# A change to a kernel

A Trainium2 kernel in raw Bass. Each change is traced through the code before it is run; then its result is given, and at the end why.

## The kernel

This version passes the check below. Parts that the changes do not touch are left out, as marked.

~~~python
from contextlib import ExitStack
import concourse.bass as bass
from concourse import mybir
ALU = mybir.AluOpType
ACT = mybir.ActivationFunctionType
F32 = mybir.dt.float32
F16 = mybir.dt.float16
I32 = mybir.dt.int32
U32 = mybir.dt.uint32
AX = mybir.AxisListType
RMAX = bass.bass_isa.ReduceOp.max
P = 128
# ... lines 13 to 15 left out
LN_SCALE = 2.0 ** 10
# ... lines 17 to 21 left out
class Steps:
    def __init__(self, eng, sem, call, per, start=0):
        self.eng, self.sem, self.per, self.n = eng, sem, per, 0
        self.base = call * per + start
    def step(self, instruction):
        instruction.then_inc(self.sem, 1)
        self.n += 1
        assert self.n <= self.per
    def wait(self):
        self.eng.wait_ge(self.sem, self.base + self.n)
    def link(self, instruction):
        self.step(instruction)
        self.wait()
def apart(eng, passed):
    eng.sem_inc(passed, 1)
# ... lines 37 to 42 left out
    def take(shape, dtype, at=None):
        n = 1
        for s in shape:
            n *= s
        words = n * (2 if dtype == F16 else 4) // 4
        a = off[0] if at is None else at
        if at is None:
            off[0] += words
        assert a + words <= arena.shape[1], (a + words, arena.shape)
        v = arena[:, a:a + words]
        if dtype != F32:
            v = v.bitcast(dtype)
        names = "abcdef"[:len(shape)]
        if len(shape) > 1:
            v = v.rearrange(f"p ({' '.join(names)}) -> p {' '.join(names)}",
                            **{names[i]: shape[i] for i in range(1, len(shape))})
        return v
    return take, off
class ExpertWeights:
    CH = 8
    SK = 6
    def __init__(self, nc, st, arena, at, w1, b1, w2):
        def sem(name):
            return st.enter_context(nc.semaphore(name))
        self.w1, self.b1, self.w2 = w1, b1, w2
        self.E, self.D, self.F = E, D, F = w1.shape
        self.KD, self.KF = D // P, F // P
        take, _ = cutter(arena[:, at:])
# ... lines 71 to 78 left out
        self.b1_loaded, self.b1_turned, self.en_made, self.init = (
            sem(s) for s in ("b1_loaded", "b1_turned", "en_made", "init3"))
# ... lines 81 to 83 left out
        self.pool_passed = sem("pool_passed_w")
    def load(self, sp, e, second):
        D, F, KF = self.D, self.F, self.KF
# ... lines 87 to 95 left out
    def reduce_max(self, pool, u):
        pool.wait_ge(self.mx_step, 5 * (u + 1))
        apart(pool, self.pool_passed)
        pool.partition_all_reduce(self.mw, self.mw, P, RMAX).then_inc(self.mx_all, 1)
    def max_part(self, dve, u, c):
        dve.wait_ge(self.raw_loaded[c], 16 * (u + 1))
        n = self.KD * self.F // 4
        s = Steps(dve, self.mx_step, u, 5)
        s.n = c
        s.step(dve.tensor_reduce(self.mw4[:, c:c + 1], self.raw[:, c * n:(c + 1) * n], AX.X, ALU.max,
                                 apply_absolute_value=True))
        if c == 3:
            s.wait()
            s.step(dve.tensor_reduce(self.mw, self.mw4, AX.X, ALU.max))
    def scales(self, dve, u, second):
        s = Steps(dve, self.s_step, u, self.SK)
        mw, wp2, hp2, hb = self.mw, self.wp2, self.hp2, self.hb
        dve.wait_ge(self.mx_all, u + 1)
        s.link(dve.tensor_scalar(mw, mw, TINY, None, ALU.max))
        s.link(dve.tensor_scalar(wp2.bitcast(I32), mw.bitcast(I32), EXPONENT, None, ALU.bitwise_and))
        if second:
            s.step(dve.tensor_scalar(self.s2.bitcast(I32), wp2.bitcast(I32), -1, float((254 + TOP) << 23),
                                     ALU.mult, ALU.add))
            s.link(dve.tensor_scalar(self.inv2, wp2, hp2[:, 0:1], 2.0 ** (-2 * TOP), ALU.mult, ALU.mult))
            s.n += 2
            dve.sem_inc(self.s_step, 2)
        else:
            s.step(dve.tensor_scalar(self.s1.bitcast(I32), wp2.bitcast(I32), -1, float((254 + TOP) << 23),
                                     ALU.mult, ALU.add))
            s.link(dve.scalar_tensor_tensor(out=hb, in0=mw, scalar=float(self.D), in1=self.mb, op0=ALU.mult,
                                            op1=ALU.add))
            s.link(dve.tensor_scalar(hp2.bitcast(I32), hb.bitcast(I32), EXPONENT, None, ALU.bitwise_and))
            dve.tensor_scalar(self.inv1, wp2, 2.0 ** -TOP / LN_SCALE, None, ALU.mult)
            s.link(dve.tensor_scalar(self.sh.bitcast(I32), hp2.bitcast(I32), -1, float((254 + TOP) << 23),
                                     ALU.mult, ALU.add))
    def split(self, second):
        return (self.w2s, self.s2) if second else (self.w1s, self.s1)
    def high_part(self, act, u, c, second):
        n = self.KD * self.F // self.CH
        w, sc = self.split(second)
        if c == 0:
            act.wait_ge(self.s_step, self.SK * u + 3)
        act.mul(w[:, 0, c * n:(c + 1) * n], self.raw[:, c * n:(c + 1) * n], sc[:, 0:1]).then_inc(self.s_hi, 1)
    def low_part(self, dve, u, c, second):
        n = self.KD * self.F // self.CH
        w, sc = self.split(second)
        dve.wait_ge(self.s_hi, self.CH * u + c + 1)
        dve.scalar_tensor_tensor(out=w[:, 1, c * n:(c + 1) * n], in0=self.raw[:, c * n:(c + 1) * n],
                                 scalar=sc[:, 0:1], in1=w[:, 0, c * n:(c + 1) * n], op0=ALU.mult,
                                 op1=ALU.subtract).then_inc(self.s_lo, 1)
class MergeOperands:
    def __init__(self, nc, st, arena, at, NB, w_qv, b_qv, g_x, g_f, w_r, b_r, hc):
        def sem(name):
            return st.enter_context(nc.semaphore(name))
        self.w_qv, self.b_qv, self.g_x, self.g_f, self.w_r, self.b_r, self.hc = w_qv, b_qv, g_x, g_f, w_r, b_r, hc
        self.D = D = w_qv.shape[1]
        self.KD = KD = D // P
        self.FT = FT = 3 * KD
        E = w_r.shape[1]
        take, off = cutter(arena)
        self.Wt = take([FT, 2, D], F16)
        late = take([2 * KD, D], F32)
        self.ft, self.x2 = [None] * 2, [None] * 2
# ... lines 159 to 166 left out
        take, _ = cutter(arena[:, at:])
        self.bqb, self.brb = take([D], F32), take([E], F32)
# ... lines 169 to 172 left out
        self.cY, self.cR, self.tx, self.tf, self.rw = (take([1], F32) for _ in range(5))
# ... lines 174 to 180 left out
        self.x_loaded = [sem("x2_loaded_0"), sem("x2_loaded_1")]
        self.y_done = sem("y_done")
# ... lines 183 to 211 left out
    def reduce_max(self, pool):
        pool.wait_ge(self.mx_router, 1)
        pool.wait_ge(self.mx_done, 4)
        pool.partition_all_reduce(self.mx, self.mx, P, RMAX).then_inc(self.mx_all, 1)
    def scales(self, dve):
        mx, t1, u, up2, sig, sc3 = self.mx, self.t1, self.u, self.up2, self.sig, self.sc3
        cinv = self.hc["ctx_inv"]
        dve.wait_ge(self.mx_all, 1)
        s = Steps(dve, self.prep, 0, 40)
        s.link(dve.scalar_tensor_tensor(out=t1[:, 0:1], in0=mx[:, 3:4], scalar=32.0, in1=mx[:, 0:1],
                                        op0=ALU.mult, op1=ALU.add))
        s.link(dve.tensor_scalar(t1[:, 0:1], t1[:, 0:1], 1 / LN_SCALE, TINY, ALU.mult, ALU.max))
        s.link(dve.scalar_tensor_tensor(out=t1[:, 1:2], in0=mx[:, 2:3], scalar=32.0, in1=mx[:, 1:2],
                                        op0=ALU.mult, op1=ALU.max))
        s.link(dve.scalar_tensor_tensor(out=u, in0=t1[:, 1:2], scalar=cinv, in1=t1[:, 0:1],
                                        op0=ALU.mult, op1=ALU.max))
        s.link(dve.tensor_scalar(up2.bitcast(I32), u.bitcast(I32), EXPONENT, None, ALU.bitwise_and))
        s.link(dve.tensor_scalar(sig.bitcast(I32), up2.bitcast(I32), -1, float((254 + TOP) << 23),
                                 ALU.mult, ALU.add))
        s.step(dve.tensor_scalar(sc3[:, 0:1], sig, 1 / LN_SCALE, None, ALU.mult))
        s.step(dve.tensor_scalar(sc3[:, 1:2], sig, cinv, None, ALU.mult))
        s.step(dve.tensor_scalar(sc3[:, 2:3], sig, cinv, 32.0, ALU.mult, ALU.mult))
        self.scaled = self.steps = s.n
# ... lines 235 to 244 left out
        s.step(dve.scalar_tensor_tensor(out=wrs[:, :, 1, :], in0=wr, scalar=rsc[:, 0:1], in1=wrs[:, :, 0, :],
                                        op0=ALU.mult, op1=ALU.subtract))
# ... lines 247 to 258 left out
        s.step(dve.scalar_tensor_tensor(out=self.W[0][:, k, :], in0=self.W[3][:, k, :],
                                        scalar=self.hcn[:, k:k + 1], in1=self.W[0][:, k, :], op0=ALU.mult,
                                        op1=ALU.add))
# ... lines 262 to 276 left out
    def merge(self, pe, q, out):
        pe.wait_ge(self.f_loaded[0], 16)
        for n, k in enumerate(self.ORDER):
            pe.wait_ge(self.w_lo, n + 1)
            for s, r in ((0, 0), (0, 1), (1, 0)):
                mm = pe.matmul(out[:, q, :], self.ft[0][:, k // self.KD, s, k % self.KD, q * P:(q + 1) * P],
                               self.Wt[:, k, r, :], start=(n + s + r == 0), stop=(n == self.FT - 1 and s == 1))
        mm.then_inc(self.y_done, 1)
# ... lines 285 to 290 left out
def attention(nc, st, ps, arena, cst, x, ctx, w_sim, b_sim, feats, rows, hc_out, mg):
    D = x.shape[1]
    KD = D // P
    NI, J = x.shape[0], ctx.shape[0]
    IB = 256
    NB = NI // IB
    QT = IB // P
    U = NI // P
    JT = -(-J // P)
    FT = mg.FT
    JR = J - (JT - 1) * P
    TC = 4
    CW = TC * P
    NC = -(-J // CW)
# ... lines 305 to 307 left out
    LAST = NC - 1
# ... lines 309 to 312 left out
    take, off = cutter(arena)
# ... lines 314 to 322 left out
    S = take([2, J + -J % 4], F32)
# ... lines 324 to 328 left out
    PT = take([LAST, 2 * TC, P], F16)
# ... lines 330 to 339 left out
    ew, ewt = take([U], F32), take([QT], F32)
# ... lines 341 to 347 left out
    stats, mv, sd, rs = take([QT, 6], F32), take([QT, 2], F32), take([QT], F32), take([QT], F32)
    gtop, ngt, f, fw = (take([1], F32) for _ in range(4))
    lneps, warm = take([1], F32), take([1], F32)
    ident, identf, onesf = cst["ident"], cst["identf"], cst["onesf"]
# ... lines 352 to 359 left out
    psY_first = ps[:, 2:4, :]
    psX, psH = ps[:, 0, 0:P], ps[:, 1, 0:KD + 1]
    def sem(name):
        return st.enter_context(nc.semaphore(name))
# ... lines 364 to 371 left out
    x_loaded, ln_step, ln_sd, ln_hi, ln_lo, e_out = (sem(s) for s in ("x_loaded", "ln_step", "ln_sd", "ln_hi", "ln_lo",
# ... lines 373 to 376 left out
    qk_done, scores_ready, max_done, m_step, exp_done, hi_done, p_ready, l_step, av_done = (
        sem(s) for s in ("qk_done", "scores_ready", "max_done", "m_step", "exp_done", "hi_done", "p_ready",
                         "l_step", "av_done"))
# ... lines 380 to 385 left out
    sp_passed, dve_passed = sem("sp_passed"), sem("dve_passed")
    mg.f_lo, mg.f_all = f_lo, 2 * U
    LK, EK = 3 * QT + 1, QT + 1
    RK, MK, GK, HK = 3, 2, 4, 7
# ... lines 390 to 396 left out
    def sync(sp):
# ... lines 398 to 449 left out
        def body(b, first=False, last=False, norms=True, loads=True, piece=None, early=False):
# ... lines 451 to 518 left out
        body(1, first=True, piece=(0, 1))
# ... lines 520 to 524 left out
        body(NB, last=True, norms=False, loads=False)
# ... lines 526 to 543 left out
    def vector(dve):
        def norm_stats(b):
# ... lines 546 to 549 left out
            s.wait()
# ... lines 551 to 561 left out
        def norm_lo(b):
            for q in range(QT):
                dve.wait_ge(ln_hi, QT * b + q + 1)
                dve.tensor_tensor(eh[:, q, 1, :], xrow(b, q), eh[:, q, 0, :], ALU.subtract).then_inc(ln_lo, 1)
        def norm_weight(b):
            s = Steps(dve, ew_step, b, EK)
            dve.wait_ge(ln_step, LK * (b + 1))
            for q in range(QT):
                if q:
                    s.wait()
# ... lines 572 to 578 left out
            s.wait()
            s.step(dve.tensor_scalar(ew[:, bass.ds(b * QT, QT)], ewt, 1 / LN_SCALE, bs[:, 0:1], ALU.mult, ALU.add))
        def query_rows(u, b, q, row, at):
            s = Steps(dve, row_step, u, RK, at)
            if not isinstance(u, int) or u:
                s.wait()
# ... lines 585 to 589 left out
        def query_lo(u, q, row):
            dve.wait_ge(row_hi, u + 1)
            dve.tensor_tensor(qh[:, q, 1, :], row, qh[:, q, 0, :], ALU.subtract).then_inc(row_step, 1)
# ... lines 593 to 626 left out
        def turned(j):
            dve.wait_ge(ct_done, j + 1)
            dve.tensor_copy(ctxT[:, :, j * P:(j + 1) * P], psT[j % 2]).then_inc(ct_out[j % 2], 1)
        def tail_low():
            low = slice(COPIES[1], COPIES[1] + JR)
            dve.wait_ge(ct_turned[LAST], 32)
# ... lines 633 to 641 left out
        def low(u, par, c):
            dve.wait_ge(hi_done, NC * u + c + 1)
# ... lines 644 to 648 left out
            else:
                dve.scalar_tensor_tensor(out=stl[:, 1, :], in0=p[:, 0:P], scalar=pscale[:, c:c + 1],
                                         in1=stl[:, 0, :], op0=ALU.mult, op1=ALU.subtract)
                dve.scalar_tensor_tensor(out=stl[:, 2, COPIES[2]:COPIES[2] + JR], in0=p[:, P:P + JR],
                                         scalar=pscale[:, c:c + 1], in1=stl[:, 2, 0:JR], op0=ALU.mult,
                                         op1=ALU.subtract).then_inc(p_ready, 1)
# ... lines 655 to 659 left out
        def pool_top(u, b, par):
            s = Steps(dve, hc_step, u, HK)
            if not isinstance(u, int) or u:
                s.wait()
# ... lines 664 to 683 left out
        def output_lows(u, q):
            for n, v in enumerate((hq, ehs)):
                dve.wait_ge(f_hi, 2 * u + n + 1)
                dve.tensor_tensor(feat[:, q, n, 1, :], v, feat[:, q, n, 0, :], ALU.subtract).then_inc(f_lo, 1)
        def half(b, i, first=False, last=False, norms=True):
            u = 2 * b + i
            par, old = i, 1 - i
# ... lines 691 to 764 left out
        s.link(dve.tensor_reduce(wmx, w23b, AX.X, ALU.max, apply_absolute_value=True))
        s.link(dve.scalar_tensor_tensor(out=bound, in0=wmx[:, 1:2], scalar=32.0, in1=wmx[:, 0:1],
                                        op0=ALU.mult, op1=ALU.add))
# ... lines 768 to 776 left out
        dve.tensor_copy(ident, identf).then_inc(eye, 1)
# ... lines 778 to 842 left out
        half(1, 0, first=True)
        half(1, 1, first=True)
# ... lines 845 to 857 left out
    def scalar(act):
# ... lines 859 to 867 left out
        def split_high(p):
# ... lines 869 to 871 left out
            act.activation(ctxN[:, 2 * p:2 * p + 2, 0, :], raw[:, 2 * p:2 * p + 2, :], ACT.Identity,
                           bias=zero[:, 0:1], scale=gscale[:, 2 * p // TC:2 * p // TC + 1]).then_inc(c_hi, 1)
        def query_high(u, q, row, ready):
# ... lines 875 to 877 left out
            act.copy(qh[:, q, 0, :], row).then_inc(row_hi, 1)
# ... lines 879 to 882 left out
        def norm_hi(b):
            if not isinstance(b, int) or b:
                act.wait_ge(e_out, 16 * b)
            for q in range(QT):
                act.wait_ge(ln_step, LK * b + 2 * QT + 2 + q)
                act.copy(eh[:, q, 0, :], xrow(b, q)).then_inc(ln_hi, 1)
        def scores(n, bank, par, c, freed=None):
# ... lines 890 to 893 left out
            act.activation(slot(par, c), psS[bank][:, 0:w], ACT.Identity, bias=zero[:, 0:1],
                           scale=sinv[:, c:c + 1]).then_inc(scores_ready, 1)
        def probabilities(u, par, c):
# ... lines 897 to 911 left out
            if c < LAST:
                act.activation(stage[:, c % 2, 0, :], p, ACT.Identity, bias=zero[:, 0:1], scale=pscale[:, c:c + 1])\
                   .then_inc(hi_done, 1)
            else:
                act.activation(stl[:, 0, :], p[:, 0:P], ACT.Identity, bias=zero[:, 0:1], scale=pscale[:, c:c + 1])
                to = stl[:, 2, 0:2 * 32].rearrange("p (r c) -> p r c", c=32)[:, :, 0:JR]
                act.activation(to, p[:, None, P:P + JR].broadcast_to([P, 2, JR]), ACT.Identity, bias=zero[:, 0:1],
                               scale=pscale[:, c:c + 1]).then_inc(hi_done, 1)
        def pool_weight(u):
            act.wait_ge(hc_step, HK * u + 3)
            act.activation(rw, tz, ACT.Exp, bias=npool[:, 0:1]).then_inc(hc_w, 1)
        def output_highs(u, q):
            for n, v in enumerate((hq, ehs)):
# ... lines 925 to 927 left out
                act.copy(feat[:, q, n, 0, :], v).then_inc(f_hi, 1)
        def half(b, i, first=False, last=False, norms=True):
            u = 2 * b + i
            par, old = i, 1 - i
# ... lines 932 to 953 left out
        def total_weight():
            act.wait_ge(hc_all, 2)
            act.activation(f, tz[:, 0:1], ACT.Exp, bias=ngt[:, 0:1]).then_inc(f_ready, 1)
        act.wait_ge(made, 4)
        act.activation(warm, zero, ACT.Sqrt, bias=lneps[:, 0:1], scale=1.0)
# ... lines 959 to 972 left out
        act.copy(qT[:, 0], psQ).then_inc(q0_ready, 1)
# ... lines 974 to 1010 left out
        half(1, 0, first=True)
        half(1, 1, first=True)
# ... lines 1013 to 1024 left out
    def tensor(pe):
# ... lines 1026 to 1059 left out
        def products(u, q, c, first=False):
# ... lines 1061 to 1064 left out
            for j in range(a, z):
# ... lines 1066 to 1068 left out
                for s, r in ((0, 0), (0, 1), (1, 0)):
                    turned = PT[:, c, s * TC + j - a, :] if c < LAST else PTl[:, s, :]
                    mm = pe.matmul(psO[q], turned, ctxN[:, j, r, :], start=(j + s + r == 0), stop=False)
            mm.then_inc(av_done, 1)
        def half(b, i, first=False, last=False):
# ... lines 1074 to 1128 left out
        half(1, 0, first=True)
        half(1, 1, first=True)
# ... lines 1131 to 1140 left out
def merge_and_route(nc, st, ps, arena, cst, x, feats, rows, x1_out, mg, ew):
    D = x.shape[1]
    KD = D // P
    NI = x.shape[0]
    IB = 256
    NB, QT = NI // IB, IB // P
    E = ew.E
    CAP = rows.shape[0] // E
# ... lines 1149 to 1166 stand in the diff
    lsum, lr = take([QT], F32), take([QT], F32)
    g2 = take([QT, 2], F32)
    m8, ix = take([QT, 8], F32), take([QT, 8], U32)
    ixf, ixc = take([2, QT], F32), take([2, QT], F32)
    oh = take([2, QT, E], F32)
    mask = take([QT, E], F16)
# ... lines 1173 to 1179 stand in the diff
    ident = cst["ident"]
    bqb, brb, wrs, cY, cR, tf = mg.bqb, mg.brb, mg.wrs, mg.cY, mg.cR, mg.tf
    psY, psY_first = [ps[:, 0:2, :], ps[:, 6:8, :]], ps[:, 2:4, :]
    psR = [ps[:, n, :].bitcast(F16).rearrange("p (c i) -> p c i", i=P) for n in (2, 5)]
# ... lines 1184 to 1186 left out
    def sem(name):
        return st.enter_context(nc.semaphore(name))
    made, start = sem("made2"), sem("start")
    f_loaded, x_loaded = mg.f_loaded, mg.x_loaded
    x_stored = [sem("x1_stored_0"), sem("x1_stored_1")]
    y_done = mg.y_done
# ... lines 1193 to 1202 stand in the diff
    RQ1, RQ = 9, 9 + 21
# ... lines 1204 to 1210 stand in the diff
            sp.wait_ge(x_stored[v], 16 * (n + 1))
            apart(sp, sp_passed)
        ew.load(sp, 0, False)
        with sp.Fori(0, NB // 2 - 1) as n:
            for v in range(2):
                sp.wait_ge(y_done, QT * (2 * n + v + 1))
                apart(sp, sp_passed)
                mg.load_feats(sp, feats, 2 * n + v + 2, v)
                store(2 * n + v, v, n)
                sp.wait_ge(y_step, YK * (2 * n + v + 1))
# ... lines 1221 to 1227 stand in the diff
    def gpsimd(pool):
        pool.wait_ge(mg.f_lo, mg.f_all)
        pool.memset(lneps, LN_EPS / LN_SCALE ** 2).then_inc(made, 1)
        pool.memset(trif, 1.0).then_inc(made, 1)
        pool.iota(tok, pattern=[[P, NI // P]], base=0, channel_multiplier=1).then_inc(made, 1)
        pool.iota(iota8, pattern=[[1, E]], base=0, channel_multiplier=0,
                  allow_small_or_imprecise_dtypes=True).then_inc(made, 1)
# ... lines 1235 to 1297 stand in the diff
            n = qs.stop - qs.start
            dve.wait_ge(logits, ready)
            s.link(dve.scalar_tensor_tensor(out=lg[:, qs], in0=psG[:, qs], scalar=cR[:, 0:1], in1=bcast(brb, n),
                                            op0=ALU.mult, op1=ALU.add))
            apart(dve, dve_passed)
            for q in range(qs.start, qs.stop):
                s.step(dve.max(m8[:, q, :], lg[:, q, :]))
            s.wait()
# ... lines 1306 to 1309 left out
            s.step(dve.tensor_tensor(lgx[:, qs, E:E + 2], m8[:, qs, 0:2], spread(m8[:, qs, 0], 2), ALU.subtract))
            s.wait()
            s.link(dve.tensor_copy(ixf[:, :, qs], ix[:, qs, 0:2].rearrange("p q k -> p k q")))
            for k in range(2):
                s.step(dve.tensor_tensor(oh[:, k, qs], bcast(iota8, n), spread(ixf[:, k, qs], E), ALU.is_equal))
# ... lines 1315 to 1323 stand in the diff
            s.link(dve.reciprocal(lr[:, qs], lsum[:, qs]))
# ... lines 1325 to 1332 stand in the diff
            dve.wait_ge(counted, passed)
            for q in range(first + 1, last + 1):
                s.link(dve.tensor_tensor(base[:, q, :], base[:, q - 1, :], psK[:, QT + q - 1, :], ALU.add))
            s.step(dve.tensor_tensor(count, base[:, last, :], psK[:, QT + last, :], ALU.add))
            s.link(dve.tensor_tensor(pos[:, qs], psK[:, qs], base[:, qs], ALU.add))
            for k in range(2):
                s.step(dve.tensor_tensor(ohp[:, k, qs], oh[:, k, qs], pos[:, qs], ALU.mult))
            s.wait()
            s.link(dve.tensor_reduce(pk[:, :, qs], ohp[:, :, qs], AX.X, ALU.add))
            s.step(dve.tensor_scalar(kp[:, :, qs], pk[:, :, qs], float(CAP), None, ALU.is_lt))
# ... lines 1343 to 1349 stand in the diff
            s.step(dve.scalar_tensor_tensor(out=info[:, :, 1:3], in0=wk[:, qs], scalar=tf[:, 0:1],
                                            in1=spread(wi[:, qs], 2), op0=ALU.mult, op1=ALU.mult))
            return s
# ... lines 1353 to 1362 stand in the diff
            assert s.n == RQ1
# ... lines 1364 to 1411 stand in the diff
        dve.wait_ge(ew.b1_loaded, 16)
# ... lines 1413 to 1524 stand in the diff
                for s, r in ((0, 0), (0, 1), (1, 0)):
                    mm = pe.matmul(psG[:, q, :], xT[:, q, s, k, :], wrs[:, k, r, :],
                                   start=(k + s + r == 0), stop=(k == KD - 1 and s == 1))
# ... lines 1528 to 1532 left out
        def counts(c):
            pe.wait_ge(r_step, RK * c + R1)
# ... lines 1535 to 1549 stand in the diff
                counts(b - 2)
            merge(b, v, 0, 6, FT, old)
# ... lines 1552 to 1558 stand in the diff
        def last_body():
            b = NB - 1
            pe.wait_ge(f_loaded[1], 16 * (NB // 2))
# ... lines 1562 to 1587 stand in the diff
    E, D, F, KD, KF, CH, SK = ew.E, ew.D, ew.F, ew.KD, ew.KF, ew.CH, ew.SK
    CAP = rows.shape[0] // E
    ST = CAP // P
    HALF = CAP // 2
    ROW = rows.shape[1]
    NT = out.shape[0]
    take, off = cutter(arena[:, :EARLY])
# ... lines 1595 to 1597 left out
    info = take([ST, 4], F32)
# ... lines 1599 to 1609 left out
    def sem(name):
        return st.enter_context(nc.semaphore(name))
# ... lines 1612 to 1616 left out
    sp_passed = sem("sp_passed_3")
    AK = 7
    def sync(sp):
# ... lines 1620 to 1622 left out
        def turn_rows(e):
            for h in range(2):
                sp.dma_start_transpose(XT.rearrange("p s k c -> p (s k) c")[:, :, h * HALF:(h + 1) * HALF],
                                       rows[bass.ds(e * CAP + h * HALF, HALF), 0:D].bitcast(F16))\
                    .then_inc(xt_loaded[h], 16)
# ... lines 1628 to 1635 stand in the diff
        sp.wait_ge(s_lo, CH)
        ew.load(sp, 0, True)
        with sp.Fori(0, E - 1) as e:
# ... lines 1639 to 1641 left out
            sp.wait_ge(s_lo, CH * (2 * e + 2))
# ... lines 1643 to 1645 left out
            sp.wait_ge(s_lo, CH * (2 * e + 3))
# ... lines 1647 to 1649 left out
    def gpsimd(pool):
        def add_rows(e, more=True):
            for t in range(ST):
                pool.wait_ge(o_scaled, ST * e + t + 1)
                apart(pool, ew.pool_passed)
                pool.indirect_dma_start(
                    out=out, out_offset=bass.IndirectOffsetOnAxis(ap=tk[1][:, t:t + 1], axis=0),
                    in_=oa[t % 2], in_offset=None, bounds_check=NT - 1, oob_is_err=False,
                    compute_op=ALU.add).then_inc(added, 16)
# ... lines 1659 to 1666 left out
    def vector(dve):
# ... lines 1668 to 1680 left out
        def layer_1(e, first=False):
            for f in range(KF):
# ... lines 1683 to 1693 left out
                dve.scalar_tensor_tensor(out=hT[:, f, 1, :], in0=h32[f % 2], scalar=sh[:, 0:1],
                                         in1=hT[:, f, 0, :], op0=ALU.mult, op1=ALU.subtract).then_inc(h_lo, 1)
        def layer_2(e, more=True):
            for t in range(ST):
# ... lines 1698 to 1703 left out
                dve.scalar_tensor_tensor(out=o32[t % 2], in0=psO[:, t % 2, :], scalar=inv2[:, 0:1], in1=b2b,
                                         op0=ALU.mult, op1=ALU.add).then_inc(o_bias, 1)
# ... lines 1706 to 1716 left out
        layer_1(0, first=True)
# ... lines 1718 to 1722 left out
    def scalar(act):
        def layer_1(e):
            for f in range(KF):
# ... lines 1726 to 1731 left out
                act.activation(h32[f % 2].rearrange("p (h i) -> p h i", h=2), psH[:, f % 2], ACT.Gelu,
                               bias=b1T[:, bass.ds(n, 1)], scale=inv1[:, 0:1]).then_inc(g_done, 1)
# ... lines 1734 to 1752 left out
    def tensor(pe):
        def layer_1(e):
            pe.wait_ge(s_lo, CH * (2 * e + 1))
# ... lines 1756 to 1768 left out
        def layer_2(e):
            pe.wait_ge(s_lo, CH * (2 * e + 2))
# ... lines 1771 to 1786 left out
def gated_layer(nc, x, ctx, g_x, g_f, w_sim, b_sim, w_qv, b_qv, w_r, b_r, w1, b1, w2, b2, out):
    x, ctx, out = (a.rearrange("o n d -> (o n) d") for a in (x, ctx, out))
    NI, D = x.shape
    E = w_r.shape[1]
    CAP = max(1, int(1.25 * NI / E))
    ROW = D + 4
    with ExitStack() as st:
        def sbuf(name, shape, dtype):
            return st.enter_context(nc.sbuf_tensor(name, shape, dtype))[:]
        arena = sbuf("arena", [P, 52400], F32)
# ... lines 1797 to 1800 left out
        ps = st.enter_context(nc.psum_tensor("ps", [P, 8, 512], F32))
        feats = nc.dram_tensor("feats", [NI, 3, 2, D], F16, kind="Internal").ap()
        rows = nc.dram_tensor("rows", [E * CAP, ROW], F32, kind="Internal").ap()
        mg = MergeOperands(nc, st, arena, SMALL, NI // 256, w_qv, b_qv, g_x, g_f, w_r, b_r, hc)
        sp_1, pool_1, dve_1, act_1, pe_1 = attention(nc, st, ps, arena[:, :SMALL], cst, x, ctx, w_sim, b_sim, feats,
                                                    rows, hc, mg)
# ... lines 1807 to 1813 stand in the diff
            sp_1(sp)
            sp_2(sp)
            sp_3(sp)
        @block.gpsimd
        def _(pool):
# ... lines 1819 to 1822 left out
        def _(dve):
# ... lines 1824 to 1827 left out
        def _(act):
# ... lines 1829 to 1832 left out
        def _(pe):
# ... lines 1834 to 1852 left out
~~~

## The check

Each version is built for the chip and then run in the instruction-level simulator with its race detector on. The run must end, and the outputs must be finite and agree with the reference within bounds. A version can fail by a data race, a semaphore race, a deadlock, NaN or inf, wrong values, a read of memory that it has not written, or a refusal by the build. The simulator fills memory that was never written with NaN and refuses most reads of bytes that still belong to an earlier tile.

## Change 1, to the kernel above

~~~diff
--- before.py
+++ after.py
@@ -1149,18 +1149,21 @@
     NS = E * CAP
     FT = mg.FT
     ROW = rows.shape[1]
-    LAST = 5
-    SPLITS = {5: (0, 1), 6: (2, 3), 7: (4, 5), 8: (6, 7)}
-    assert ew.CH == 8 and LAST == 5
+    MAXES = {4: 0, 5: 1, 6: 2, 7: 3}
+    SCALED = 8
+    SPLITS = {9: (0, 1), 10: (2, 3), 11: (4, 5), 12: (6, 7)}
+    assert ew.CH == 8
+    NR = 4
     FAR = 8192.0
     take, _ = cutter(arena[:, mg.end:EARLY])
     Wt = mg.Wt
     ft, x2 = mg.ft, mg.x2
     xn = take([QT, D], F32)
-    row = [take([QT, ROW], F32) for _ in range(3)]
+    row = [take([QT, ROW], F32) for _ in range(NR)]
     halves = [r.bitcast(F16) for r in row]
     xT = take([QT, 2, KD, P], F16)
-    stats, mv, sd, rs = take([QT, 6], F32), take([QT, 2], F32), take([QT], F32), take([QT], F32)
+    stats, mv = take([QT, 6], F32), take([QT, 2], F32)
+    sd, rs, shift = take([QT], F32), take([QT], F32), take([QT], F32)
     lneps = take([1], F32)
     iota8, tok = take([E], F32), take([NI // P], U32)
     lg, lgx, ex = take([QT, E], F32), take([QT, E + 2], F32), take([QT, E + 2], F32)
@@ -1173,7 +1176,7 @@
     count = take([E], F32)
     base, pos, ohp = take([QT, E], F32), take([QT, E], F32), take([2, QT, E], F32)
     pk, kp, tot, away = (take([2, QT], F32) for _ in range(4))
-    dsti = [take([2, QT], U32) for _ in range(3)]
+    dsti = [take([2, QT], U32) for _ in range(NR)]
     wk, wsum, wi = take([QT, 2], F32), take([QT], F32), take([QT], F32)
     tri, ones = take([P], F16), take([P], F16)
     trif = take([P], F32)
@@ -1193,10 +1196,15 @@
     y_step, sd_done, hi_done, turned, xt_ready, logits, e_done, r_step, counted = (sem(s) for s in (
         "y_step", "sd_done", "row_hi", "turned", "xt_ready", "logits", "e_done", "r_step",
         "counted"))
-    sent, row_free = [[sem(f"{name}_{v}") for v in range(2)] for name in ("sent", "row_free")]
-    sp_passed, dve_passed, pool_passed = (sem(f"{e}_passed_2") for e in ("sp", "dve", "pool"))
-    YK = 2 * QT + 2 * QT + 1 + 2 * QT
+    sent = [sem(f"sent_{r}") for r in range(NR)]
+    sp_passed, dve_passed = sem("sp_passed_2"), sem("dve_passed_2")
+    YQ = [QT + 1, QT + 3]
+    YN = QT + 2 * QT + QT
+    YK = YN + 2 + 2 * QT
+    YL = 7
     YB = YK * (NB - 1)
+    def earlier(b):
+        return 16 * 2 * QT * (b // NR)
     R1 = 7 + 2 * QT
     RK = R1 + 20 + QT
     RB = RK * (NB - 1)
@@ -1204,7 +1212,7 @@
     def sync(sp):
         sp.dma_start(ew.b1n, ew.b1.rearrange("e (f p) -> (e f) p", p=P)).then_inc(ew.b1_loaded, 16)
         def store(b, v, n):
-            sp.wait_ge(y_step, YK * b + 2 * QT)
+            sp.wait_ge(y_step, YK * b + YQ[1])
             apart(sp, sp_passed)
             sp.dma_start(x1_out[bass.ds(b * IB, IB), :].rearrange("(q p) d -> p q d", p=P), x2[v])\
                 .then_inc(x_stored[v], 16)
@@ -1221,7 +1229,7 @@
                 apart(sp, sp_passed)
                 mg.load_x(sp, x, 2 * n + v + 2, v)
         store(NB - 2, 0, NB // 2 - 1)
-        sp.wait_ge(y_step, YB + 9)
+        sp.wait_ge(y_step, YB + QT + YL + 1)
         sp.dma_start(x1_out[(NB - 1) * IB:NB * IB, :].rearrange("(q p) d -> p q d", p=P), x2[1])\
             .then_inc(x_stored[1], 16)
         sp.wait_ge(x_stored[1], 16 * (NB // 2))
@@ -1235,63 +1243,57 @@
         pool.wait_ge(made, 4)
         pool.affine_select(out=trif, in_=trif, compare_op=ALU.is_gt, fill=0.0, base=0,
                            pattern=[[1, P]], channel_multiplier=-1).then_inc(made, 1)
-        pool.sem_inc(row_free[0], 1)
-        pool.sem_inc(row_free[1], 1)
         pool.iota(ew.en, pattern=[[1, E]], base=0, channel_multiplier=0,
                   allow_small_or_imprecise_dtypes=True).then_inc(ew.en_made, 1)
         pool.wait_ge(ew.init, 1)
         pool.partition_all_reduce(ew.mb, ew.mb, P, RMAX).then_inc(ew.en_made, 1)
-        def scatter(r, q, v):
+        def scatter(r, q):
             for k in range(2):
                 pool.indirect_dma_start(
                     out=rows, out_offset=bass.IndirectOffsetOnAxis(ap=dsti[r][:, k, q:q + 1], axis=0),
                     in_=row[r][:, q, :], in_offset=None, bounds_check=NS - 1, oob_is_err=False)\
-                    .then_inc(sent[v], 16)
-        def send_block(n, v):
-            pool.wait_ge(r_step, RK * (2 * n + v + 1))
-            apart(pool, pool_passed)
+                    .then_inc(sent[r], 16)
+        for b in range(NB - 1):
+            pool.wait_ge(r_step, RK * (b + 1))
+            if b >= 2:
+                pool.wait_ge(sent[(b - 2) % NR], earlier(b - 2) + 16 * 2 * QT)
             for q in range(QT):
-                scatter(v, q, v)
-        def send(n):
-            for v in range(2):
-                send_block(n, v)
-                pool.wait_ge(sent[v], 32 * QT * (n + 1))
-                pool.sem_inc(row_free[v], 1)
-        with pool.Fori(0, NB // 2 - LAST + 1) as n:
-            send(n)
-        ew.reduce_max(pool, 0)
-        with pool.Fori(NB // 2 - LAST + 1, NB // 2 - 1) as n:
-            send(n)
-        send_block(NB // 2 - 1, 0)
+                scatter(b % NR, q)
+            if b == SCALED - 3:
+                ew.reduce_max(pool, 0)
         for q in range(QT):
             pool.wait_ge(r_step, RB + RQ * (q + 1))
-            scatter(2, q, 1)
+            scatter((NB - 1) % NR, q)
     def vector(dve):
+        def add_bias(b, v, q):
+            s = Steps(dve, y_step, b, YK)
+            s.n = q
+            s.step(dve.tensor_tensor(x2[v][:, q, :], x2[v][:, q, :], bqb, ALU.add))
         def y_part(b, v, q, first=False):
             s = Steps(dve, y_step, b, YK)
-            s.n = 2 * q
-            s.link(dve.tensor_tensor(x2[v][:, q, :], x2[v][:, q, :], bqb, ALU.add))
+            s.n = YQ[q] - 1
+            s.wait()
             dve.wait_ge(y_done, QT * b + q + 1)
-            s.step(dve.scalar_tensor_tensor(out=x2[v][:, q, :], in0=(psY_first if first else psY[v])[:, q, :], scalar=cY[:, 0:1],
+            s.link(dve.scalar_tensor_tensor(out=x2[v][:, q, :], in0=(psY_first if first else psY[v])[:, q, :], scalar=cY[:, 0:1],
                                             in1=x2[v][:, q, :], op0=ALU.mult, op1=ALU.add))
-        def norm_part(b, v, n):
+            s.step(dve.bn_stats(stats[:, q, :], x2[v][:, q, :]))
+        def norm_part(b, v):
+            r = b % NR
             s = Steps(dve, y_step, b, YK)
-            s.n = 2 * QT
+            s.n = QT + 2 * QT
             s.wait()
-            for q in range(QT):
-                s.step(dve.bn_stats(stats[:, q, :], x2[v][:, q, :]))
-            s.wait()
-            apart(dve, dve_passed)
             for q in range(QT):
                 s.step(dve.bn_aggr(mv[:, q, :], stats[:, q, :]))
             dve.wait_ge(sd_done, b + 1)
             s.link(dve.reciprocal(rs, sd))
+            s.step(dve.scalar_tensor_tensor(out=shift, in0=mv[:, :, 0], scalar=-1.0, in1=rs, op0=ALU.mult, op1=ALU.mult))
             for q in range(QT):
                 s.step(dve.tensor_scalar(xn[:, q, :], x2[v][:, q, :], mv[:, q, 0:1], rs[:, q:q + 1],
                                          ALU.subtract, ALU.mult))
+            s.wait()
             for q in range(QT):
                 dve.wait_ge(hi_done, QT * b + q + 1)
-                s.step(dve.tensor_tensor(halves[v][:, q, D:2 * D], xn[:, q, :], halves[v][:, q, 0:D], ALU.subtract))
+                s.step(dve.tensor_tensor(halves[r][:, q, D:2 * D], xn[:, q, :], halves[r][:, q, 0:D], ALU.subtract))
             assert s.n == YK
         def route_1(base, qs, ready):
             s = Steps(dve, r_step, 0, RK, base)
@@ -1315,9 +1317,10 @@
             s.wait()
             s.step(dve.tensor_tensor(mask[:, qs], oh[:, 0, qs], oh[:, 1, qs], ALU.add))
             return s
-        def route_2(s, c, qs, v, exps, free, passed):
+        def route_2(s, c, qs, b, exps, passed):
             n = qs.stop - qs.start
-            info = row[v][:, qs, D:D + 4]
+            r = b % NR
+            info = row[r][:, qs, D:D + 4]
             first, last = qs.start, qs.stop - 1
             dve.wait_ge(e_done, exps)
             s.link(dve.tensor_reduce(lsum[:, qs], ex[:, qs, 0:E], AX.X, ALU.add))
@@ -1325,8 +1328,8 @@
             s.step(dve.tensor_tensor(g2[:, qs], ex[:, qs, E:E + 2], spread(lr[:, qs], 2), ALU.mult))
             s.step(dve.tensor_scalar(ixc[:, :, qs], ixf[:, :, qs], float(CAP), None, ALU.mult))
             s.step(dve.tensor_copy(base[:, first, :], count))
-            if free is not None:
-                dve.wait_ge(row_free[v], free)
+            if b >= NR:
+                dve.wait_ge(sent[r], earlier(b))
             s.step(dve.tensor_copy(info[:, :, 0:1].bitcast(U32).rearrange("p q o -> p (q o)"), tok[:, c]))
             s.step(dve.tensor_copy(info[:, :, 3], ixf[:, 0, qs]))
             s.wait()
@@ -1343,7 +1346,7 @@
             s.step(dve.tensor_scalar(away[:, :, qs], pk[:, :, qs], float(CAP), FAR, ALU.is_ge, ALU.mult))
             s.link(dve.tensor_tensor(tot[:, :, qs], pk[:, :, qs], ixc[:, :, qs], ALU.add))
             s.step(dve.tensor_tensor(wk[:, qs], kp[:, :, qs].rearrange("p k q -> p q k"), g2[:, qs], ALU.mult))
-            s.link(dve.tensor_tensor(dsti[v][:, :, qs], tot[:, :, qs], away[:, :, qs], ALU.add))
+            s.link(dve.tensor_tensor(dsti[r][:, :, qs], tot[:, :, qs], away[:, :, qs], ALU.add))
             s.link(dve.tensor_tensor(wsum[:, qs], wk[:, qs, 0], wk[:, qs, 1], ALU.add))
             s.link(dve.tensor_scalar(wsum[:, qs], wsum[:, qs], 1e-6, None, ALU.max))
             s.link(dve.reciprocal(wi[:, qs], wsum[:, qs]))
@@ -1353,10 +1356,10 @@
         def route_1_of(c):
             s = route_1(RK * c, slice(0, QT), c + 1)
             assert s.n == R1
-        def route_2_of(c, v, n):
+        def route_2_of(c):
             s = Steps(dve, r_step, c, RK)
             s.n = R1
-            s = route_2(s, bass.ds(c * QT, QT), slice(0, QT), v, c + 1, n + 1, c + 1)
+            s = route_2(s, slice(c * QT, (c + 1) * QT), slice(0, QT), c, c + 1, c + 1)
             assert s.n == RK, (s.n, RK)
         def route_1_last(q):
             s = route_1(RB + RQ * q, slice(q, q + 1), NB + q)
@@ -1364,48 +1367,53 @@
         def route_2_last(q):
             s = Steps(dve, r_step, 0, RK, RB + RQ * q)
             s.n = RQ1
-            s = route_2(s, slice((NB - 1) * QT + q, (NB - 1) * QT + q + 1), slice(q, q + 1), 2, NB + q, None, NB + q)
+            s = route_2(s, slice((NB - 1) * QT + q, (NB - 1) * QT + q + 1), slice(q, q + 1), NB - 1, NB + q, NB + q)
             assert s.n == RQ, (s.n, RQ)
-        def pre_last():
-            s = Steps(dve, y_step, NB - 1, YK + 1)
-            for q in range(QT):
-                s.step(dve.tensor_tensor(x2[1][:, q, :], x2[1][:, q, :], bqb, ALU.add))
         def rows_last(q):
-            s = Steps(dve, y_step, 0, YK + 1, YB)
-            s.n = 2 + 6 * q
-            s.wait()
+            s = Steps(dve, y_step, 0, YL * QT + QT, YB)
+            s.n = QT
+            if q == 0:
+                s.wait()
+            s.n = QT + YL * q
             dve.wait_ge(y_done, QT * (NB - 1) + q + 1)
             s.link(dve.scalar_tensor_tensor(out=x2[1][:, q, :], in0=psY[1][:, q, :], scalar=cY[:, 0:1],
                                             in1=x2[1][:, q, :], op0=ALU.mult, op1=ALU.add))
             s.link(dve.bn_stats(stats[:, q, :], x2[1][:, q, :]))
-            apart(dve, dve_passed)
             s.step(dve.bn_aggr(mv[:, q, :], stats[:, q, :]))
         def norm_last(q):
-            s = Steps(dve, y_step, 0, YK + 1, YB)
-            s.n = 2 + 6 * q + 3
+            s = Steps(dve, y_step, 0, YL * QT + QT, YB)
+            s.n = QT + YL * q + 3
             dve.wait_ge(sd_done, NB + q)
             s.link(dve.reciprocal(rs[:, q:q + 1], sd[:, q:q + 1]))
-            s.step(dve.tensor_scalar(xn[:, q, :], x2[1][:, q, :], mv[:, q, 0:1], rs[:, q:q + 1],
+            s.step(dve.scalar_tensor_tensor(out=shift[:, q:q + 1], in0=mv[:, q, 0:1], scalar=-1.0, in1=rs[:, q:q + 1],
+                                            op0=ALU.mult, op1=ALU.mult))
+            s.link(dve.tensor_scalar(xn[:, q, :], x2[1][:, q, :], mv[:, q, 0:1], rs[:, q:q + 1],
                                      ALU.subtract, ALU.mult))
-        def lows_last(q):
             dve.wait_ge(hi_done, QT * (NB - 1) + q + 1)
-            dve.tensor_tensor(halves[2][:, q, D:2 * D], xn[:, q, :], halves[2][:, q, 0:D], ALU.subtract)\
-               .then_inc(y_step, 1)
-        s = Steps(dve, start, 0, 6)
+            r = (NB - 1) % NR
+            s.step(dve.tensor_tensor(halves[r][:, q, D:2 * D], xn[:, q, :], halves[r][:, q, 0:D], ALU.subtract))
+        s = Steps(dve, start, 0, 8)
         s.step(dve.memset(ones, 1.0))
         s.step(dve.memset(count, 0.0))
-        for v in range(3):
-            s.step(dve.memset(row[v][:, :, D:D + 4], 0.0))
-        def body(b, v, n, routed=2):
+        for r in range(NR):
+            s.step(dve.memset(row[r][:, :, D:D + 4], 0.0))
+        def body(b):
+            v, n = b % 2, b // 2
             dve.wait_ge(x_loaded[v], 16 * (n + 1))
-            if routed == 2:
-                route_2_of(b - 2, v, n - 1)
-            y_part(b, v, 0, not routed)
-            if routed:
+            for q in range(QT):
+                add_bias(b, v, q)
+            if b >= 2:
+                route_2_of(b - 2)
+            y_part(b, v, 0, not b)
+            if b:
                 route_1_of(b - 1)
-            y_part(b, v, 1, not routed)
-            norm_part(b, v, n)
-        body(0, 0, 0, routed=0)
+            if b == NB - 2:
+                dve.wait_ge(x_loaded[1], 16 * (NB // 2))
+                for q in range(QT):
+                    add_bias(NB - 1, 1, q)
+            y_part(b, v, 1, not b)
+            norm_part(b, v)
+        body(0)
         dve.wait_ge(made, 5)
         s.step(dve.tensor_copy(tri, trif))
         s.wait()
@@ -1413,112 +1421,98 @@
         dve.tensor_reduce(ew.mb, ew.b1n, AX.X, ALU.max, apply_absolute_value=True).then_inc(ew.init, 1)
         dve.wait_ge(ew.b1_turned, 1)
         dve.tensor_copy(ew.b1T, psB).then_inc(ew.init, 1)
-        body(1, 1, 0, routed=1)
-        with dve.Fori(1, NB // 2 - LAST) as n:
-            body(2 * n, 0, n)
-            body(2 * n + 1, 1, n)
-        dve.wait_ge(ew.en_made, 2)
-        for n in range(NB // 2 - LAST, NB // 2):
-            for v in range(2):
-                if 2 * n + v == NB - 1:
-                    break
-                body(2 * n + v, v, n)
-                m = 2 * (n - NB // 2 + LAST) + v
-                if m < 4:
-                    ew.max_part(dve, 0, m)
-                for c in SPLITS.get(m, ()):
-                    ew.low_part(dve, 0, c, False)
-                if m == 4:
-                    ew.scales(dve, 0, False)
-        dve.wait_ge(x_loaded[1], 16 * (NB // 2))
-        pre_last()
-        route_2_of(NB - 3, 1, NB // 2 - 2)
+        for b in range(1, NB - 1):
+            body(b)
+            if b in MAXES:
+                ew.max_part(dve, 0, MAXES[b])
+            for c in SPLITS.get(b, ()):
+                ew.low_part(dve, 0, c, False)
+            if b == SCALED:
+                dve.wait_ge(ew.en_made, 2)
+                ew.scales(dve, 0, False)
+        route_2_of(NB - 3)
         rows_last(0)
         route_1_of(NB - 2)
         norm_last(0)
-        lows_last(0)
-        route_2_of(NB - 2, 0, NB // 2 - 1)
+        route_2_of(NB - 2)
         route_1_last(0)
         rows_last(1)
         norm_last(1)
-        lows_last(1)
         route_2_last(0)
         route_1_last(1)
         route_2_last(1)
     def scalar(act):
-        def body(b, v, n, routed=True):
-            if routed:
-                c = b - 1
-                for q in range(QT):
-                    act.wait_ge(turned, QT * c + q + 1)
-                    act.copy(xT[:, q].rearrange("p s k i -> p (s k) i"), psR[q]).then_inc(xt_ready, 1)
-                act.wait_ge(r_step, RK * c + 3 + 2 * QT)
-                act.activation(ex, lgx, ACT.Exp).then_inc(e_done, 1)
-            act.wait_ge(y_step, YK * b + 4 * QT)
-            act.activation(sd, mv[:, :, 1], ACT.Sqrt, bias=lneps[:, 0:1], scale=1 / LN_SCALE ** 2)\
-               .then_inc(sd_done, 1)
-            act.wait_ge(row_free[v], n + 1)
-            for q in range(QT):
-                act.wait_ge(y_step, YK * b + 4 * QT + 2 + q)
-                act.copy(halves[v][:, q, 0:D], xn[:, q, :]).then_inc(hi_done, 1)
         def copy_turned(c, q):
             act.wait_ge(turned, QT * c + q + 1)
             act.copy(xT[:, q].rearrange("p s k i -> p (s k) i"), psR[q]).then_inc(xt_ready, 1)
-        def rows_last(q):
-            act.wait_ge(y_step, YB + 2 + 6 * q + 3)
+        def exp_of(c):
+            act.wait_ge(r_step, RK * c + 3 + 2 * QT)
+            act.activation(ex, lgx, ACT.Exp).then_inc(e_done, 1)
+        def body(b):
+            v, r = b % 2, b % NR
+            if b:
+                for q in range(QT):
+                    copy_turned(b - 1, q)
+                exp_of(b - 1)
+            act.wait_ge(y_step, YK * b + YN)
+            act.activation(sd, mv[:, :, 1], ACT.Sqrt, bias=lneps[:, 0:1], scale=1 / LN_SCALE ** 2)\
+               .then_inc(sd_done, 1)
+            if b >= NR:
+                act.wait_ge(sent[r], earlier(b))
+            act.wait_ge(y_step, YK * b + YN + 2)
+            for q in range(QT):
+                act.activation(halves[r][:, q, 0:D], x2[v][:, q, :], ACT.Identity, bias=shift[:, q:q + 1],
+                               scale=rs[:, q:q + 1]).then_inc(hi_done, 1)
+        def sd_last(q):
+            act.wait_ge(y_step, YB + QT + YL * q + 3)
             act.activation(sd[:, q:q + 1], mv[:, q, 1:2], ACT.Sqrt, bias=lneps[:, 0:1], scale=1 / LN_SCALE ** 2)\
                .then_inc(sd_done, 1)
-            act.wait_ge(y_step, YB + 2 + 6 * q + 5)
-            act.copy(halves[2][:, q, 0:D], xn[:, q, :]).then_inc(hi_done, 1)
+        def high_last(q):
+            r = (NB - 1) % NR
+            if q == 0:
+                act.wait_ge(sent[r], earlier(NB - 1))
+            act.wait_ge(y_step, YB + QT + YL * q + 5)
+            act.activation(halves[r][:, q, 0:D], x2[1][:, q, :], ACT.Identity, bias=shift[:, q:q + 1],
+                           scale=rs[:, q:q + 1]).then_inc(hi_done, 1)
         def exp_last(q):
             act.wait_ge(r_step, RB + RQ * q + 5)
             act.activation(ex[:, q], lgx[:, q], ACT.Exp).then_inc(e_done, 1)
-        def tail():
-            for q in range(QT):
-                copy_turned(NB - 2, q)
-            rows_last(0)
-            act.wait_ge(r_step, RK * (NB - 2) + 3 + 2 * QT)
-            act.activation(ex, lgx, ACT.Exp).then_inc(e_done, 1)
-            copy_turned(NB - 1, 0)
-            rows_last(1)
-            exp_last(0)
-            copy_turned(NB - 1, 1)
-            exp_last(1)
         act.wait_ge(made, 1)
-        body(0, 0, 0, routed=False)
-        body(1, 1, 0)
-        with act.Fori(1, NB // 2 - LAST) as n:
-            body(2 * n, 0, n)
-            body(2 * n + 1, 1, n)
-        for n in range(NB // 2 - LAST, NB // 2):
-            for v in range(2):
-                if 2 * n + v == NB - 1:
-                    break
-                body(2 * n + v, v, n)
-                m = 2 * (n - NB // 2 + LAST) + v
-                for c in SPLITS.get(m, ()):
-                    ew.high_part(act, 0, c, False)
-        tail()
+        for b in range(NB - 1):
+            body(b)
+            for c in SPLITS.get(b, ()):
+                ew.high_part(act, 0, c, False)
+        for q in range(QT):
+            copy_turned(NB - 2, q)
+        sd_last(0)
+        exp_of(NB - 2)
+        high_last(0)
+        copy_turned(NB - 1, 0)
+        exp_last(0)
+        sd_last(1)
+        high_last(1)
+        copy_turned(NB - 1, 1)
+        exp_last(1)
     def tensor(pe):
         def merge(b, v, q, k0, k1, old=True):
             if old and k0 == 0:
-                pe.wait_ge(y_step, YK * (b - 2) + 2 * q + 2)
+                pe.wait_ge(y_step, YK * (b - 2) + YQ[q])
             for k in range(k0, k1):
                 for s, r in ((0, 0), (0, 1), (1, 0)):
                     mm = pe.matmul(psY[v][:, q, :], ft[v][:, k // KD, s, k % KD, q * P:(q + 1) * P], Wt[:, k, r, :],
                                    start=(k + s + r == 0), stop=(k == FT - 1 and s == 1))
             if k1 == FT:
                 mm.then_inc(y_done, 1)
-        def turn_tile(v, q):
+        def turn_tile(r, q):
             for s in range(2):
                 for k in range(KD):
                     mm = pe.transpose(psR[q][:, s * KD + k, :],
-                                      halves[v][:, q, s * D + k * P:s * D + (k + 1) * P], ident)
+                                      halves[r][:, q, s * D + k * P:s * D + (k + 1) * P], ident)
             mm.then_inc(turned, 1)
-        def turn_rows(c, v):
+        def turn_rows(c, r):
             for q in range(QT):
-                pe.wait_ge(y_step, YK * c + 5 * QT + 2 + q)
-                turn_tile(v, q)
+                pe.wait_ge(y_step, YK * c + YN + 2 + QT + q + 1)
+                turn_tile(r, q)
         def router_tile(c, q):
             pe.wait_ge(xt_ready, QT * c + q + 1)
             for k in range(KD):
@@ -1535,15 +1529,15 @@
             pe.matmul(psK[:, 0:QT, :], tri, mask, start=True, stop=True)
             pe.matmul(psK[:, QT:2 * QT, :], ones, mask, start=True, stop=True).then_inc(counted, 1)
         def turn_last(q):
-            pe.wait_ge(y_step, YB + 2 + 6 * (q + 1))
-            turn_tile(2, q)
+            pe.wait_ge(y_step, YB + QT + YL * (q + 1))
+            turn_tile((NB - 1) % NR, q)
         def router_last(q):
             router_tile(NB - 1, q).then_inc(logits, 1)
         def counts_last(q):
             pe.wait_ge(r_step, RB + RQ * q + RQ1)
             pe.matmul(psK[:, q, :], tri, mask[:, q], start=True, stop=True)
             pe.matmul(psK[:, QT + q, :], ones, mask[:, q], start=True, stop=True).then_inc(counted, 1)
-        def body(b, v, n, old=True):
+        def body(b, v, n, r, old=True):
             pe.wait_ge(f_loaded[v], 16 * (n + 1))
             merge(b, v, 0, 0, 6, old)
             if old:
@@ -1552,7 +1546,7 @@
             if not old:
                 pe.wait_ge(ew.b1_loaded, 16)
                 pe.transpose(psB, ew.b1n, cst["identf"]).then_inc(ew.b1_turned, 1)
-            turn_rows(b - 1, 1 - v)
+            turn_rows(b - 1, r)
             merge(b, v, 1, 0, 6, old)
             router(b - 1)
             merge(b, v, 1, 6, FT, old)
@@ -1562,26 +1556,25 @@
             merge(b, 1, 0, 0, 5)
             counts(NB - 3)
             merge(b, 1, 0, 5, 9)
-            turn_rows(NB - 2, 0)
+            turn_rows(NB - 2, (NB - 2) % NR)
             merge(b, 1, 0, 9, FT)
-            merge(b, 1, 1, 0, 3)
             router(NB - 2)
-            merge(b, 1, 1, 3, 6)
+            merge(b, 1, 1, 0, 6)
             counts(NB - 2)
             merge(b, 1, 1, 6, 8)
             turn_last(0)
-            merge(b, 1, 1, 8, 10)
+            merge(b, 1, 1, 8, 11)
             router_last(0)
-            merge(b, 1, 1, 10, FT)
+            merge(b, 1, 1, 11, FT)
             counts_last(0)
             turn_last(1)
             router_last(1)
             counts_last(1)
-        body(1, 1, 0, old=False)
-        with pe.Fori(1, NB // 2 - 1) as n:
-            body(2 * n, 0, n)
-            body(2 * n + 1, 1, n)
-        body(NB - 2, 0, NB // 2 - 1)
+        body(1, 1, 0, 0, old=False)
+        with pe.Fori(0, (NB - 4) // NR) as m:
+            for i in range(NR):
+                body(NR * m + 2 + i, i % 2, 2 * m + 1 + i // 2, (1 + i) % NR)
+        body(NB - 2, 0, NB // 2 - 1, (NB - 3) % NR)
         last_body()
     return sync, gpsimd, vector, scalar, tensor, sent
 def experts(nc, st, ps, arena, cst, ew, b2, rows, out, sent, rows_sent):
@@ -1628,8 +1621,8 @@
         def load_b2(e):
             sp.dma_start(b2b, b2[bass.ds(e, 1), :].partition_broadcast(P).rearrange("p o d -> p (o d)"))\
                 .then_inc(b2_loaded, 16)
-        for v in range(2):
-            sp.wait_ge(sent[v], 16 * rows_sent)
+        for r in sent:
+            sp.wait_ge(r, 16 * rows_sent)
         turn_rows(0)
         load_info(0)
         load_b2(0)
@@ -1807,7 +1800,7 @@
         ew = ExpertWeights(nc, st, arena, EARLY, w1, b1, w2)
         sp_2, pool_2, dve_2, act_2, pe_2, sent = merge_and_route(nc, st, ps, arena, cst, x, feats, rows, out, mg, ew)
         sp_3, pool_3, dve_3, act_3, pe_3 = experts(nc, st, ps, arena, cst, ew, b2, rows, out,
-                                                  sent, NI // P)
+                                                  sent, 2 * (NI // P) // len(sent))
         block = st.enter_context(nc.Block())
         @block.sync
         def _(sp):
~~~

### Trace

1. The diff, in order.
   - Constants and tiles: `MAXES`, `SCALED = 8`, new `SPLITS`, `NR = 4`; `row` and `dsti` become rings of four, and `shift` is added.
   - Semaphores: `sent[r]` for four rings, `row_free` removed. `YQ`, `YN`, `YK`, `YL`, `earlier` are set.
   - SP: `store` and the final store wait on new `y_step` values.
   - Pool: the loop is unrolled, with a `sent[(b-2)%NR]` wait, and `reduce_max` after block 5.
   - DVE: `add_bias` is separate, `bn_stats` moves into `y_part`, `norm_part` makes `shift`, `route_2` waits on `sent[r]`. The tail functions are rewritten, and `body(b)` adds the biases of block NB-1 when `b == NB - 2`.
   - ACT: highs come from `x2[v]` through scale `rs` and bias `shift`.
   - PE: new `YQ` waits, ring index `r`, `Fori(0, (NB - 4) // NR)`, and re-split tail merges.
   - Experts: SP waits on all `sent`, and the `sent` count changes.

2. Ring totals. QT = 2, so a block sends 4 DMAs, 64 counts, on `sent[b % 4]`. `earlier(4)` = 64 means block 0 has landed; `earlier(5)` = 64 on `sent[1]` means block 1. The final count is 16 * 2 * (2 NB) / 4 = 16 NB, and NB/4 blocks of 64 per ring also give 16 NB when 4 divides NB. NI is not printed; NB = 16 is taken for numbers. For blocks up to NB-2, the next increment of a ring needs `r_step` of the block whose DVE step waits on that ring, so those waits cannot see later increments. Each full 64 is the landing of all four DMAs, which is what the Trainium skill asks of a DMA semaphore.

3. Reuse of `halves[r]`. ACT writes block 4 into ring 0 after `sent[0]` >= 64. The scatter of block 0 followed `r_step` of block 0, which needed logits, hence the PE transposes of that ring. DVE lows follow `hi_done`, and `info` and `dsti` are written after DVE's own `sent` wait. Ordered.

4. PE indices. `body(1,1,0,0)` turns block 0 in ring 0. In the loop b = 4m+2+i, and b-1 has ring (1+i)%4; m = 0 gives blocks 2 to 5, m = 2 gives 10 to 13. Then `body(14, ..., (13)%4)` turns ring 1. `n = 2m+1+i//2` equals b//2. All agree.

5. Pool and the expert preparation. Could `reduce_max` at block 5 block the scatter of block 6 while DVE needs it? Block 5 is routed in DVE body 7, `max_part` 3 follows body 7, and `mx_step` reaches 5. Of the scatters, DVE body 8 needs only `sent[2]` >= 64, block 2, and, through ACT's highs, `sent[0]` >= 128, block 4. Then `scales` waits on `mx_all`. ACT's `high_part` at 9 needs `s_step` from DVE at 8. No cycle. The growth is one ROW-wide pair plus small tiles; `EARLY` and `mg.end` are left out, so the total cannot be formed.

6. `y_step` in an ordinary body, relative to YK*b, with YN = 8 and YK = 14. Biases give 1, 2. `y_part` 0 waits 2, merge gives 3, wait 3, `bn_stats` 4. `y_part` 1 waits 4, merge 5, wait 5, `bn_stats` 6. `bn_aggr` gives 7, 8; reciprocal 9; shift 10; xn 11, 12; lows 13, 14. ACT waits 8 for sd and 10 for the highs, with shift and rs complete. PE waits 13 and 14. SP's `store` waits 5, after both merges. These counts are right for b from 0 to NB-3.

7. ACT's new read of `x2[v]`. Can SP reload it under ACT? SP waits YK*(b+1), which contains the lows, each after `hi_done`. Closed by `dve.wait_ge(hi_done, QT * b + q + 1)`. The operands `rs` and `shift` are [P, 1] slices in SBUF, and `halves` is SBUF, so placement is legal.

8. Tail counts from YB: rows_last(0) waits 2, then 3, 4, 5. ACT's `sd_last` waits 5. Reciprocal 6, shift 7, ACT high waits 7, xn 8, low 9, and `turn_last(0)` waits 9. `rows_last(1)` gives 10, and the final store waits YB+2+7+1 = 10. These agree if exactly 14*15 + 2 increments precede.

9. The body for b = NB-2 = 14, base 196. Does the early bias of block 15 disturb the count? The printed line `if b == NB - 2:` runs `add_bias(NB - 1, 1, q)` between `y_part(b, v, 0, ...)` and `y_part(b, v, 1, ...)`. `Steps.step` does `instruction.then_inc(self.sem, 1)` whatever `s.n` is. So the actual increments are:
   - 197, 198: biases of block 14; 199, 200: merge q0 and its `bn_stats`.
   - 201, 202: biases of block 15, meant to be YB+1 and YB+2 = 211, 212.
   - 203: merge q1; 204: `bn_stats` q1; 205, 206: `bn_aggr`.

10. Waits against those numbers. `y_part(14, 0, 1)` sets `s.n = 4`, issues the merge into `x2[0][:, 1, :]`, then `link` sets n = 5 and waits for 201. That value is already given by the first bias of block 15. The next instruction, `bn_stats(stats[:, 1, :], x2[0][:, 1, :])`, reads the bytes the merge is still writing, with no effective wait. The Trainium skill's VectorE page says that the drain does not make a same-engine read-after-write safe and that AWS's compiler treats one as needing a semaphore.

11. Does any other wait close it? SP's `store(NB - 2, ...)` waits 196 + 5 = 201, so its DMA from `x2[0]` may start before the q1 merge, whose increment is 203. The merge itself still waits for `y_done` 30 from PE, so the store can start well ahead. The earlier SP waits, `y_done` up to 28 and `y_step` up to 196, do not cover it. ACT waits 196 + 8 = 204, reached by `bn_stats` q1 before either `bn_aggr` writes `mv`, so Sqrt reads `mv` unordered. The `norm_part` wait for 202 likewise misses both of the q1 steps. All four miss by two counts.

12. Is it a semaphore race instead? Every `y_step` increment comes from DVE, which is a strict FIFO queue, so value 201 has one source. The wait is deterministic but protects the wrong instruction. That leaves unordered memory accesses. No deadlock arises: the block 15 load needs `y_step` 196 and `y_done` 28, both reached before this point, and values come early rather than late.

13. Forecast: a data race on `x2[0]` in block NB-2, present in the count on every schedule, joined by the early store and the early read of `mv`. Wrong values would be a consequence met later. The ring, PE indexing and tail counts hold.

Verdict before the run: it fails with a data race (chance of passing: 4 in 100).

### Result

The version failed with a data race.

~~~text
RaceCondition: Single-core race (core 0)
WRITE(arena) without proper synchronization with prior op READ(arena) that updates x1_stored_0 to 128, but this WRITE only waited on x1_stored_0 >= 112. The prior op is SDMA packets on HWDGE queue of SP (qSPDynamicHW) engines 0,1,2,3,4,5,6,7,8,9,10,11,12,13,14,15 (#427 on engine 0).
Prior Instruction I-808 :  SP DMACopy out=[dt.float32@out_set+1835008:[[512, 128], [65536, 2], [1, 512]]] in=[dt.float32@arena_set+13312:[[52400, 128], [512, 2], [1, 512]]] queue=qSPDynamicHW mode=Copy oob_is_err=True cce_op=AluOpType.bypass single_packet=False ant_dge_precooked=True  update:S[x1_stored_0]+=16
Current Instruction I-3503 : DVE TensorScalarPtr wait:S[y_done]>=30 out=[dt.float32@arena_set+13824:[[52400, 128], [1, 512]]] in=[dt.float32@ps_set+512:[[4096, 128], [1, 512]], dt.float32@arena_set+52297:[[52400, 128], [1, 1]], dt.float32@arena_set+13824:[[52400, 128], [1, 512]]] op0=AluOpType.mult reverse0=False op1=AluOpType.add reverse1=False apply_transpose=False is_tensor_scalar_addr=False is_scalar_tensor_tensor=True is_tensor_tensor_scan=False negate_second_output=False  update:S[y_step]++1
~~~

## Trying a fix

Step 11 found this. I-808 is SP's block 14 store (1835008 = 14 * 256 * 512), released at `y_step` 201 by block 15's first bias. I-3503 merges q1 into `x2[0]` at 13312 + 512; DVE's 112 covers only seven stores. The biases must be counted after `norm_part`.

~~~diff
--- before.py
+++ after.py
@@ -1408,10 +1408,10 @@
             if b:
                 route_1_of(b - 1)
+            y_part(b, v, 1, not b)
+            norm_part(b, v)
             if b == NB - 2:
                 dve.wait_ge(x_loaded[1], 16 * (NB // 2))
                 for q in range(QT):
                     add_bias(NB - 1, 1, q)
-            y_part(b, v, 1, not b)
-            norm_part(b, v)
         body(0)
         dve.wait_ge(made, 5)
~~~

Block 14 now gives 197 to 210 in its own order, so 201 follows its q0 steps and both biases, and 203 for q1 comes before the store at 201 only if `YQ[1]` reads right: 196 + 5 is the q1 merge itself. The biases of block 15 give 211 and 212, as `rows_last(0)` expects. No tile or count is added, and the load of block 15 needs only 196. The risk is a fault further on in the tail or the experts. Chance of passing: 82 in 100.

The patched version passed the check.

The pass, in the simulator and not on a chip, bears out the count of block 14. The patch cures the fault and gives up the early place of the last biases. The cause's "must be counted after `norm_part`" is too strong: a separate semaphore would also do, with `rows_last` waiting on it and the tail recounted. The forecast's "203 for q1" is wrong: the q1 merge now gives 201, and 203 is a `bn_aggr`. The block 15 load needs more than the "only 196" of `y_step`: it also follows `y_done` 28 and the landing of block 13's store.

## Why change 1 failed

The rule comes from the code: a threshold on a running counter covers the instructions it counts only if no increment that it does not count can come before theirs, and `then_inc` adds to the same counter whatever `s.n` holds. The old kernel ran `pre_last()` after `body(NB - 2)`. On a chip. The failing version was not run there, but it would be exposed: nothing in it makes the store follow the merge, so stale rows can reach `x1_out`.

The trace in hindsight. Steps 9 to 11 decided it: the increments of block 14 written out, then each wait laid against them. The reported pair is the one in step 11, the `store` against the q1 merge. Step 13 put it beside `bn_stats` and `mv`; those pairs follow from the code but were not reported, and the patched version lacks them, since its count is again 201 for the merge, 202 for its `bn_stats`, and 203 and 204 for the two `bn_aggr`. The message settles the assumed `NB` = 16 of step 2: the store of block 14 brings `x1_stored_0` to 128, and `y_done` 30 is 2 · 14 + 2. The patched version's simulator pass supports the ring, PE index and Pool checks of steps 2 to 5, and the tail counts of step 8, whose condition of exactly 14 · 15 + 2 earlier increments the patch leaves met. The space question in step 5 rested on left-out lines; the failing version built.

To carry over. When a change moves, adds or removes an instruction that increments a shared step counter, list the real increment order and compare every wait on that counter, on all engines, with the instruction it is meant to cover.
